# A change to a kernel

A Trainium2 kernel in raw Bass for eight cores. Each change is traced through the code before it is run; then its result is given, and at the end why.

## The inputs

From the reference program:

~~~python
kernel_name = 'mk_seq_preln_d1_jaxref_1024_10f608'
def setup_inputs(seed: int = 0):
    np.random.seed(seed)
    _w = jnp.asarray
    def _L0_attn_setup():
        import jax, jax.numpy as jnp
        import numpy as np
        DIM = 1024
        HEADS = 16
        DHEAD = 64
        INNER = HEADS * DHEAD
        B, N = (1, 2048)
        ROPE_BASE = 10000.0
        LN_EPS = 1e-05
        def rope_tables(seq_len, d, dtype):
            theta = 1.0 / ROPE_BASE ** (jnp.arange(0, d, 2, dtype=dtype) / d)
            pos = jnp.arange(seq_len, dtype=dtype)
            freqs = pos[:, None] * theta[None, :]
            emb = jnp.concatenate([freqs, freqs], axis=-1)
            return (jnp.cos(emb), jnp.sin(emb))
        def apply_rotary(x, cos, sin):
            x1, x2 = (x[..., ::2], x[..., 1::2])
            x_rot = jnp.stack([-x2, x1], axis=-1).reshape(x.shape)
            return x * cos + x_rot * sin
        key = jax.random.key(seed)
        ks = jax.random.split(key, 6)
        x = jax.random.normal(ks[0], (B, N, DIM), dtype=jnp.float32)
        gamma = jnp.ones((DIM,), dtype=jnp.float32)
        Wq = jax.random.normal(ks[1], (DIM, INNER), dtype=jnp.float32) * 0.02
        Wkv = jax.random.normal(ks[2], (DIM, 2 * INNER), dtype=jnp.float32) * 0.02
        W_bilinear = jnp.eye(DHEAD, dtype=jnp.float32)[None] + jax.random.normal(ks[3], (HEADS, DHEAD, DHEAD), dtype=jnp.float32) * 0.02
        Wo = jax.random.normal(ks[4], (INNER, DIM), dtype=jnp.float32) * 0.02
        return {'x': x, 'gamma': gamma, 'Wq': Wq, 'Wkv': Wkv, 'W_bilinear': W_bilinear, 'Wo': Wo}
    _L0_attn_in = _L0_attn_setup()
    def _L0_ffn_setup():
        import jax, jax.numpy as jnp
        import numpy as np
        B, S, D, H, E, K = (4, 1024, 1024, 2048, 8, 2)
        key = jax.random.key(seed)
        ks = jax.random.split(key, 5)
        s = 0.02
        return {'x': jax.random.normal(ks[0], (B, S, D), jnp.float32), 'W1': jax.random.normal(ks[1], (E, H, D), jnp.float32) * s, 'b1': jnp.zeros((E, H), jnp.float32), 'W2': jax.random.normal(ks[2], (E, D, H), jnp.float32) * s, 'b2': jnp.zeros((E, D), jnp.float32), 'Wg': jax.random.normal(ks[3], (E, D), jnp.float32) * s, 'bg': jnp.zeros((E,), jnp.float32)}
    _L0_ffn_in = _L0_ffn_setup()
    _d = {
        "L0_attn_x": _L0_attn_in["x"],
        "L0_attn_gamma": _L0_attn_in["gamma"],
        "L0_attn_Wq": _L0_attn_in["Wq"],
        "L0_attn_Wkv": _L0_attn_in["Wkv"],
        "L0_attn_W_bilinear": _L0_attn_in["W_bilinear"],
        "L0_attn_Wo": _L0_attn_in["Wo"],
        "L0_ffn_W1": _L0_ffn_in["W1"],
        "L0_ffn_b1": _L0_ffn_in["b1"],
        "L0_ffn_W2": _L0_ffn_in["W2"],
        "L0_ffn_b2": _L0_ffn_in["b2"],
        "L0_ffn_Wg": _L0_ffn_in["Wg"],
        "L0_ffn_bg": _L0_ffn_in["bg"],
    }
    _x0 = _d["L0_attn_x"]
    _d["L0_attn_x"] = jax.random.normal(jax.random.fold_in(jax.random.key(seed), 1), (4, 4096, 1024), dtype=_x0.dtype)
    del _x0
    return _d
~~~

## The kernel

This version passes the check below. Parts that the changes do not touch are left out, as marked.

~~~python
import itertools
import numpy as np
import ml_dtypes
from contextlib import ExitStack
import concourse.bass as bass
import concourse.mybir as mybir
from concourse.bass_utils import run_bass_kernel_spmd
F32 = mybir.dt.float32
BF16 = mybir.dt.bfloat16
U32 = mybir.dt.uint32
AF = mybir.ActivationFunctionType
ALU = mybir.AluOpType
AX = mybir.AxisListType
SEQ = 4096
OWN = 2048
D = 1024
# ... lines 17 to 29 left out
VT = 384
SBUF_BYTES = 207 * 1024
class Arena:
    def __init__(self, nc, st):
        self.words = SBUF_BYTES // 4
        self.t = st.enter_context(nc.sbuf_tensor("arena", [128, self.words], F32))
        self.off = 0
        self.marks = []
    def _alloc(self, bytes_pp):
        off = (self.off + 63) // 64 * 64
        assert off + bytes_pp <= SBUF_BYTES, f"arena overflow: {off}+{bytes_pp}"
        self.off = off + bytes_pp
        return off
    def f32(self, cols, rows=128):
        off = self._alloc(cols * 4)
        return self.t[0:rows, off // 4: off // 4 + cols]
    def bf16(self, cols, rows=128):
        off = self._alloc(cols * 2 + (cols * 2) % 4)
        nw = (cols * 2 + 3) // 4
        return self.t[0:rows, off // 4: off // 4 + nw].bitcast(BF16)[:, 0:cols]
    def u32(self, cols):
        return self.f32(cols).bitcast(U32)
    def mark(self):
        self.marks.append(self.off)
    def reset(self):
        self.off = self.marks.pop()
# ... lines 56 to 62 left out
def build_nc():
# ... lines 64 to 67 left out
    wq = dt("wq", [D, D], F32, kind="ExternalInput").ap()
# ... lines 69 to 91 left out
    with ExitStack() as st:
        S = Sems(nc, st)
        A = Arena(nc, st)
        PB = st.enter_context(nc.psum_tensor("PB", [128, 4096], F32))
        pb = [PB[:, i * 512:(i + 1) * 512] for i in range(8)]
        pbT = PB[:, 3584:4096].bitcast(BF16)
        pbU = [PB[:, 3072:3584].bitcast(BF16), pbT]
        pbV = [PB[:, 0:512].bitcast(BF16), PB[:, 512:1024].bitcast(BF16)]
        c_ident = A.bf16(128)
        c_rot = A.bf16(128)
        c_ones128b = A.bf16(128)
        c_onesrow = A.f32(128, rows=1)
        c_wbt = A.bf16(H * DH)
        c_b1 = A.f32(NEXP * (HID // 128))
        c_wg = A.bf16(8 * NEXP)
        c_bg = A.f32(NEXP, rows=1)
        c_identf = A.f32(128)
        c_iota = A.f32(40)
        c_tok = A.u32(16)
        c_tri = A.bf16(128)
        c_gamma = A.f32(8)
        c_eps = A.f32(1)
        c_eps2 = A.f32(1)
# ... lines 115 to 123 stand in the diff
        a_sin = A.bf16(SEQ)
        a_wk = A.bf16(D)
        a_wq = A.bf16(D)
        a_wv = A.bf16(2 * D)
        a_raw = [A.bf16(512) for _ in range(3)]
        a_t1 = [A.bf16(512) for _ in range(3)]
        a_t2 = A.bf16(512)
        a_qr = [A.bf16(512) for _ in range(2)]
# ... lines 132 to 137 stand in the diff
        a_kT = [A.bf16(SEQ) for _ in range(2)]
        a_qT = [A.bf16(OWN) for _ in range(2)]
        v_off = A.off
        a_v = [A.bf16(32 * VT) for _ in range(2)]
        v_end = A.off
        A.off = max(A.off, base + 133 * 1024)
        a_xnT = A.bf16(8 * SEQ).rearrange("p (d t) -> p d t", t=SEQ)
        ao_off = base + 148 * 1024
        assert A.off <= SBUF_BYTES, A.off
        A.off = ao_off
        a_aoT = A.bf16(8 * OWN)
        A.off = p_off
        n_xn = [A.bf16(D) for _ in range(4)]
        n_x = [A.f32(D)]
        assert A.off <= p_off + NP * 2048
        A.off = v_off + 32 * VT * 2
        n_x += [A.f32(D) for _ in range(5)]
        assert A.off <= v_end
        def ones_of(g):
            return a_v[g].rearrange("p (b f) -> p b f", f=192)[:, :, 64:128]
        def values_of(g, i):
            return a_v[g][:, 2 * i * VT:(2 * i + 2) * VT].rearrange(
                "p (b k f) -> p b k f", k=3, f=64)[:, :, 0:3:2, :]
        def units_of(q):
            if q == 0:
                for c in range(8):
                    yield "k", c
                    if c < 4:
# ... lines 166 to 207 stand in the diff
            for kind, i in units_of(q):
                unit_no[q, kind, i] = len(unit_no)
                if kind in "kq":
                    raw_of[len(raw_no)] = (q, kind, i)
# ... lines 212 to 222 stand in the diff
            u = unit_no[q, kind, i]
            bank = pb[6 + u % 2]
            if piece == 0 and u >= 2:
                e.wait_ge(S["fe"], u - 1)
            if kind in "kq":
                w = a_wk if kind == "k" else a_wq
                if piece == 0 and i == 0:
# ... lines 230 to 246 stand in the diff
                                 start=(d == 0), stop=(d == 7))
            elif kind in "rs":
                src = (q, "k" if kind == "r" else "q", i)
                e.wait_ge(S["fe"], unit_no[src] + 1)
                r = e.matmul(bank, c_rot, a_raw[raw_no[src] % 3], start=True, stop=True)
            elif kind == "b":
                e.wait_ge(S["qr"], 4 * q + i + 1)
                e.wait_ge(S["wbs"], 1)
                for hp in range(2):
                    r = e.matmul(bank[hp * 64:hp * 64 + 64, :],
                                 c_wbt[hp * 64:hp * 64 + 64,
                                       (2 * q + hp) * 64:(2 * q + hp + 1) * 64],
                                 a_qr[i % 2][hp * 64:hp * 64 + 64, :], start=True, stop=True)
            elif kind == "n":
                if i < 2:
                    e.wait_ge(S["sqk"], 8 * q + 4 * i + 4)
                else:
                    e.wait_ge(S["sqq"], 4 * q + 4)
                for c in range(4):
                    r = e.matmul(bank[32 * c:32 * c + 32, :], c_ones128b[:, 0:32],
                                 (a_sqq if i == 2 else a_sqk)[c], start=True, stop=True)
            elif kind == "t":
                e.wait_ge(S["km"], q + 1)
                e.transpose(bank[0:1, 0:128], s_nm[:, 3:4], c_identf)
                r = e.transpose(bank[0:1, 128:256], s_nm[:, 2:3], c_identf)
            else:
                e.wait_ge(S["bch"], 10 * q + 10)
                r = e.matmul(bank[:, 0:1], c_onesrow, s_bv[0:1, 10:11], start=True, stop=True)
            if last:
# ... lines 276 to 282 stand in the diff
            g = group_of(q)
            if q % 2 and q < 7 or q == 0:
                e.wait_ge(S["wv"], 16 * (g + 1))
                w3 = a_wv.rearrange("p (d f) -> p d f", d=8)
                e.tensor_tensor(out=w3, in0=w3,
                                in1=c_gamma.unsqueeze(2).broadcast_to((128, 8, 256)),
                                op=ALU.mult).then_inc(S["wvs"], 1)
        def unit_dve(e, q, kind, i):
            u = unit_no[q, kind, i]
            bank = pb[6 + u % 2]
            e.wait_ge(S["fu"], u + 1)
            toks = slice(i * 512, (i + 1) * 512)
            if kind in "kq":
                n = raw_no[q, kind, i]
                if n >= 3:
                    pq, pk, pi = raw_of[n - 3]
                    e.wait_ge(S["fu"], unit_no[pq, "r" if pk == "k" else "s", pi] + 1)
                e.tensor_copy(a_raw[n % 3], bank).then_inc(S["fe"], 1)
                e.wait_ge(S["fe"], u + 1)
                if n == 0:
                    e.wait_ge(S["tcos"], 16)
                e.tensor_tensor(out=a_t1[n % 3], in0=a_raw[n % 3], in1=a_cos[:, toks],
                                op=ALU.mult).then_inc(S["t1"], 1)
            elif kind in "rs":
# ... lines 307 to 309 left out
                e.tensor_tensor(out=a_t2, in0=bank, in1=a_sin[:, toks],
                                op=ALU.mult).then_inc(S["fe"], 1)
                e.wait_ge(S["fe"], u + 1)
                e.wait_ge(S["t1"], n + 1)
                if kind == "r":
# ... lines 315 to 319 left out
                    if i >= 4:
                        e.wait_ge(S["fu"], unit_no[q, "n", 0] + 1)
                    elif q:
                        e.wait_ge(S["fu"], unit_no[q - 1, "n", 1] + 1)
                    e.tensor_tensor(out=a_sqk[i % 4], in0=a_kT[q % 2][:, toks],
                                    in1=a_kT[q % 2][:, toks], op=ALU.mult).then_inc(S["sqk"], 1)
                else:
                    if 4 * q + i >= 2:
                        pq, pi = (4 * q + i - 2) // 4, (4 * q + i - 2) % 4
                        e.wait_ge(S["fu"], unit_no[pq, "b", pi] + 1)
                    e.tensor_tensor(out=a_qr[i % 2], in0=a_t1[n % 3], in1=a_t2,
                                    op=ALU.add).then_inc(S["qr"], 1)
            elif kind == "v":
                g = group_of(q)
                if g >= 2 and i in (0, 8):
                    e.wait_ge(S["av"], 128 * (2 * g - 2))
                if g == 1 and i == 0:
                    e.wait_ge(S["ap"], 32)
                    e.memset(ones_of(1), 1.0)
                e.tensor_copy(values_of(g % 2, i), bank.rearrange(
                    "p (b k f) -> p b k f", k=2, f=64)).then_inc(S["fe"], 1)
            elif kind == "b":
                if q >= 2 and i == 0:
                    e.wait_ge(S["sim"], 128 * (q - 1))
                e.tensor_copy(a_qT[q % 2][:, toks], bank).then_inc(S["fe"], 1)
                e.wait_ge(S["fe"], u + 1)
                if q:
                    e.wait_ge(S["fu"], unit_no[q - 1, "n", 2] + 1)
                e.tensor_tensor(out=a_sqq[i], in0=a_qT[q % 2][:, toks], in1=a_qT[q % 2][:, toks],
                                op=ALU.mult).then_inc(S["sqq"], 1)
            elif kind == "n":
                if q:
                    e.wait_ge(S["fu"], unit_no[q - 1, "t", 0] + 1)
                e.tensor_reduce(s_nm[:, i:i + 1], bank, axis=AX.X, op=ALU.max).then_inc(S["fe"], 1)
                if i == last_n[q]:
                    e.wait_ge(S["fe"], u + 1)
                    e.tensor_tensor(out=s_nm[:, 3:4], in0=s_nm[:, 0:1], in1=s_nm[:, 1:2],
                                    op=ALU.max).then_inc(S["km"], 1)
            elif kind == "t":
                shift_dve(e, q, u, bank)
            else:
                e.tensor_copy(s_bias[:, q:q + 1], bank[:, 0:1]).then_inc(S["fe"], 1)
        def shift_dve(e, q, u, bank):
            def v(k):
                return s_bv[0:1, k:k + 1]
            e.tensor_reduce(s_bv[0:1, 0:2], bank[0:1, 0:256].rearrange("p (k t) -> p k t", k=2),
                            axis=AX.X, op=ALU.max).then_inc(S["fe"], 1)
            e.wait_ge(S["fe"], u + 1)
            e.tensor_tensor(out=v(2), in0=v(0), in1=v(1), op=ALU.mult).then_inc(S["bch"], 1)
# ... lines 369 to 373 left out
                            scalar2=None, op0=ALU.add).then_inc(S["bch"], 1)
            for k in range(2):
                y, done = v(4 + 3 * k), 10 * q + 3 + 3 * k
                e.wait_ge(S["bch"], done)
                e.reciprocal(v(5 + 3 * k), y).then_inc(S["bch"], 1)
                e.wait_ge(S["bch"], done + 1)
                e.scalar_tensor_tensor(out=v(6 + 3 * k), in0=v(5 + 3 * k), scalar=v(2), in1=y,
                                       op0=ALU.mult, op1=ALU.add).then_inc(S["bch"], 1)
                e.wait_ge(S["bch"], done + 2)
                e.tensor_scalar(out=v(7 + 3 * k), in0=v(6 + 3 * k),
                                scalar1=0.5 if k == 0 else -0.5,
                                scalar2=0.0 if k == 0 else SHIFT, op0=ALU.mult,
                                op1=ALU.add).then_inc(S["bch"], 1)
            e.wait_ge(S["bch"], 10 * q + 9)
            e.tensor_copy(v(11), v(10)).then_inc(S["bch"], 1)
# ... lines 389 to 420 stand in the diff
                         in_=PB[:, (t % 4) * 512:(t % 4 + 1) * 512].bitcast(BF16).rearrange(
                             "p (d c) -> p d c", d=8), func=AF.Copy).then_inc(S["xt"], 1)
        def lift_pe(e, t):
            e.wait_ge(S["ap"], t + 1)
            if t >= 4:
                e.wait_ge(S["xt"], t - 3)
            for d in range(8):
                r = e.transpose(
# ... lines 429 to 471 stand in the diff
        def begin_act(e):
# ... lines 473 to 487 stand in the diff
                    e.wait_ge(S["ap"], t - NX + 1)
                e.dma_start(out=n_x[t % NX], in_=x_roll[t * 128:(t + 1) * 128, :]).then_inc(
                    S[f"x{t % NX}"], 16)
        def const_act(e):
            e.dma_start(out=c_ident, in_=identb[:]).then_inc(S["c_ident"], 16)
            e.dma_start(out=c_rot, in_=rotmat[:]).then_inc(S["cs"], 16)
            e.dma_start(out=c_gamma, in_=gamma[:]).then_inc(S["cs"], 16)
            e.dma_start(out=c_ones128b, in_=ones128b[:]).then_inc(S["cs"], 16)
            e.dma_start(out=c_onesrow, in_=onesrow_f[:]).then_inc(S["cs"], 16)
            e.dma_start(out=c_identf, in_=identf[:]).then_inc(S["cs"], 16)
            e.dma_start(out=c_bg, in_=bg[:]).then_inc(S["cs"], 16)
            e.dma_start(out=c_b1, in_=b1c[:]).then_inc(S["cs"], 16)
            e.dma_start(out=c_iota, in_=iotas[:]).then_inc(S["cs"], 16)
            e.dma_start(out=c_tok, in_=toks[:]).then_inc(S["cs"], 16)
            e.dma_start(out=c_tri, in_=trib[:]).then_inc(S["cs"], 16)
            e.dma_start(out=a_cos, in_=costab[:]).then_inc(S["tcos"], 16)
            e.dma_start(out=a_sin, in_=sintab[:]).then_inc(S["tsin"], 16)
# ... lines 505 to 526 stand in the diff
        def scores_pe(e, n):
            p, qc, js = n // 128, n // 32 % 4, n % 32
            if n >= 2:
                e.wait_ge(S["exp"], n - 1)
            if n % 128 == 0:
                e.wait_ge(S["fe"], unit_no[p, "b", 3] + 1)
                e.wait_ge(S["kt"], 8 * p + 8)
            for hp in range(2):
                r = e.matmul(pb[(n % 2) * 2 + hp],
                             a_kT[p % 2][hp * 64:(hp + 1) * 64, js * 128:(js + 1) * 128],
                             a_qT[p % 2][hp * 64:(hp + 1) * 64, qc * 512:(qc + 1) * 512],
                             start=True, stop=True)
            r.then_inc(S["sim"], 1)
# ... lines 540 to 549 stand in the diff
                v0 = js * VT + p % 2 * 192 + hp * 64
                r = e.matmul(pb[4 + hp], a_v[p // 2 % 2][:, v0:v0 + 128],
                             a_p[n % NP][:, hp * 512:(hp + 1) * 512],
                             start=(js == 0), stop=(js == 31))
            r.then_inc(S["av"], 1)
        def values_at(s):
            for c in (s // 32 - 1, s // 32):
                for j in range(32):
                    if c >= 0 and c < 32 and c * 32 + late(j) == s:
                        yield c * 32 + j
        def attn_pe(e):
            for p in range(NPAIR):
                fill = pieces_of(p + 1) if p < 7 else iter(())
                for off in range(128):
                    n = p * 128 + off
# ... lines 565 to 572 stand in the diff
                    values_pe(e, k)
        def attn_act(e):
            e.preload_act_table(AF.Exp)
            for n in range(1024):
                p = n // 128
                if n % 128 == 0:
                    e.wait_ge(S["fe"], unit_no[p, "z", 0] + 1)
                e.wait_ge(S["sim"], n + 1)
                if n >= NP:
# ... lines 582 to 592 stand in the diff
                    e.wait_ge(S["fu"], unit_no[7, "z", 0] + 1)
            else:
# ... lines 595 to 605 stand in the diff
                    weights_dve(e, p + 1)
# ... lines 607 to 625 stand in the diff
            e.wait_ge(S["ao0"], 16 * 14)
            e.wait_ge(S["ao1"], 16 * 14)
            for p in range(7):
                e.dma_start(out=a_aoT[:, p * OWN:(p + 1) * OWN], in_=aod[p]).then_inc(
                    S["aol"], 16)
        def warm_burst(e, n=24):
            for _ in range(n):
                e.matmul(pb[7][0:1, :], c_ones128b[0:1, 0:1], c_wbt[0:1, 0:512],
                         start=True, stop=True)
        with nc.Block("attn") as blk:
            def sp(e):
                begin_sp(e)
                attn_sp(e)
            def pool(e):
                e.dma_start(out=c_wbt, in_=wbt2[:]).then_inc(S["wbt"], 16)
                weights_pool(e, 0)
# ... lines 642 to 660 left out
        assert A.off == base
# ... lines 662 to 665 left out
        b_off = A.off
        f_w1[1] = A.bf16(8 * HID)
        f_w2[1] = A.bf16(16 * D)
        c_off = A.off
# ... lines 670 to 674 left out
        f_y = [A.f32(D) for _ in range(NY)]
        f_b2 = [A.f32(D) for _ in range(2)]
        f_tok = [A.u32(NJ) for _ in range(2)]
        f_wsel = [A.f32(NJ) for _ in range(2)]
# ... lines 679 to 692 left out
        f_du = [A.u32(16) for _ in range(2)]
        f_cnt = A.f32(2)
        f_flag = A.u32(1)
        f_st = [A.f32(12) for _ in range(2)]
        f_mv = [A.f32(2) for _ in range(2)]
        f_sd = [A.f32(2) for _ in range(2)]
        end_off = A.off
        A.off = b_off
# ... lines 701 to 704 left out
        f_tT = [A.bf16(D) for _ in range(2)]
        assert A.off <= c_off
        A.off = c_off
        r_x = [A.f32(D) for _ in range(4)]
        assert A.off <= ao_off and end_off - 4096 >= ao_off + 2 * 8 * OWN or True
        A.off = b_off + 33280
        g_lnT = A.bf16(8 * OWN)
        g_res = [A.f32(D) for _ in range(16)]
        assert A.off <= SBUF_BYTES, A.off
# ... lines 714 to 716 left out
        A.off = max(A.off, end_off)
        g_comb = A.f32(128)
        g_comb2 = A.f32(128)
        assert A.off <= SBUF_BYTES, A.off
        tok4 = f_ix.rearrange("p (m e) -> p m e", e=8)
        mx3 = f_mx.rearrange("p (m e) -> p m e", e=8)
        def oproj_pe(e, m):
            for oh in range(2):
# ... lines 725 to 727 left out
                for c in range(8):
                    r = e.matmul(pb[n % 4],
# ... lines 730 to 741 left out
        def gate_pe(e, m):
# ... lines 743 to 745 left out
            for d in range(8):
                e.matmul(pb[4][:, m * 8:(m + 1) * 8], f_tT[m % 2][:, d * 128:(d + 1) * 128],
                         c_wg[:, d * 8:(d + 1) * 8], start=(d == 0), stop=False)
            e.matmul(pb[4][:, m * 8:(m + 1) * 8], c_onesrow, c_bg, start=False,
                     stop=True).then_inc(S["gate"], 1)
        def place_pe(e, g):
# ... lines 752 to 754 left out
            po = pb[5][:, g * 32:(g + 1) * 32]
# ... lines 756 to 760 left out
            for t in range(3):
                m = 4 * g + t
                r = e.matmul(pb[5][:, (m + 1) * 8:(g + 1) * 32].rearrange(
# ... lines 764 to 766 left out
            if g == 3:
                for m in range(16):
                    r = e.matmul(pb[5][:, 128:136], c_ones128b, f_ms[:, m * 8:(m + 1) * 8],
# ... lines 770 to 785 left out
        def res_dve(e, m):
            e.wait_ge(S[f"rx{m % 4}"], 16 * (m // 4 + 1))
            for oh in range(2):
                n = m * 2 + oh
                e.wait_ge(S["omm"], n + 1)
                e.tensor_tensor(out=r_x[m % 4][:, oh * 512:(oh + 1) * 512],
                                in0=r_x[m % 4][:, oh * 512:(oh + 1) * 512],
                                in1=pb[n % 4], op=ALU.add).then_inc(S["oev"], 1)
            for oh in range(2):
                e.wait_ge(S["oev"], m * 2 + oh + 1)
                e.bn_stats(f_st[m % 2][:, oh * 6:oh * 6 + 6],
# ... lines 797 to 800 left out
            e.bn_aggr(f_mv[m % 2], f_st[m % 2]).then_inc(S["lag"], 1)
        def apply_dve(e, m):
            e.wait_ge(S["lsq"], m + 1)
            e.reciprocal(f_sd[m % 2][:, 1:2], f_sd[m % 2][:, 0:1]).then_inc(S["lrc"], 1)
            e.wait_ge(S["lrc"], m + 1)
            e.tensor_scalar(out=f_xr[:, m, 0:D], in0=r_x[m % 4], scalar1=f_mv[m % 2][:, 0:1],
                            scalar2=f_sd[m % 2][:, 1:2], op0=ALU.subtract,
                            op1=ALU.mult).then_inc(S["lap"], 1)
        def top_dve(e, m):
            sl = slice(m * 8, (m + 1) * 8)
            e.wait_ge(S["gate"], m + 1)
            e.tensor_copy(f_lg[:, sl], pb[4][:, sl]).then_inc(S["glg"], 1)
# ... lines 813 to 820 left out
        def choose_dve(e, g):
            m0, c0 = 4 * g, 32 * g
            csl = slice(c0, c0 + 32)
# ... lines 824 to 837 left out
        def weigh_dve(e, g):
            m0 = 4 * g
            w1c, w2c = slice(m0, m0 + 4), slice(16 + m0, 20 + m0)
# ... lines 841 to 844 left out
            e.reciprocal(f_w[:, w1c], f_ex[:, m0:m0 + 4]).then_inc(S["gw"], 1)
            e.wait_ge(S["gw"], 4 * g + 2)
            e.tensor_tensor(out=f_w[:, w2c], in0=f_w[:, w1c], in1=f_dl[:, m0:m0 + 4],
                            op=ALU.mult).then_inc(S["gw"], 1)
# ... lines 849 to 853 left out
        def place_dve(e, g):
            m0, csl = 4 * g, slice(32 * g, 32 * g + 32)
            e.wait_ge(S["gpl"], g + 1)
            e.tensor_tensor(out=f_p2, in0=pb[5][:, csl], in1=c_iota[:, 8:40],
                            op=ALU.add).then_inc(S["gps"], 1)
            e.wait_ge(S["gps"], g + 1)
            for k, mk in enumerate((f_m1, f_m2)):
                n = g * 2 + k
                e.tensor_tensor(out=f_pr, in0=f_p2, in1=mk[:, csl], op=ALU.mult).then_inc(
# ... lines 863 to 869 left out
        def count_dve(e):
            e.wait_ge(S["gpl"], 4)
            e.tensor_reduce(f_cnt[:, 0:1], pb[5][:, 128:136], axis=AX.X, op=ALU.max).then_inc(
# ... lines 873 to 895 left out
        def pre_act(e):
            for s in range(16 + 8):
                if s == 0 or (s >= 8 and s % 4 == 0 and s < 16):
                    e.preload_act_table(AF.Sqrt)
                if s < 16:
# ... lines 901 to 903 left out
                    e.activation(out=f_sd[s % 2][:, 0:1], in_=f_mv[s % 2][:, 1:2], func=AF.Sqrt,
                                 bias=c_eps).then_inc(S["lsq"], 1)
                if 2 <= s < 18:
# ... lines 907 to 910 left out
                    e.activation(out=f_tT[m % 2], in_=pbU[m % 2], func=AF.Copy).then_inc(
# ... lines 912 to 929 left out
        def pre_pool(e):
# ... lines 931 to 933 left out
            e.wait_ge(S["fill"], 16 * NEXP)
# ... lines 935 to 1002 left out
        def turn_slots_act(e, ex, j):
# ... lines 1004 to 1007 left out
            e.activation(out=f_xT.rearrange("p (d c) -> p d c", d=8)[
                :, :, j * 128:(j + 1) * 128],
                in_=pbV[k % 2].rearrange("p (d c) -> p d c", d=8),
                func=AF.Copy).then_inc(S["xev"], 1)
        def slots_act(e):
            for j in range(NJ):
                turn_slots_act(e, 0, j)
            for ex in range(NEXP):
                for g in range(2):
                    for hf in range(16):
# ... lines 1018 to 1021 left out
                        e.activation(out=f_hT[:, hf * CAP + g * HC:hf * CAP + (g + 1) * HC],
                                     in_=pb[n % 4][:, 0:HC], func=AF.Relu,
                                     bias=c_b1[:, ex * 16 + hf:ex * 16 + hf + 1]).then_inc(
# ... lines 1025 to 1027 left out
        def slots_pe(e):
            for j in range(NJ):
                turn_slots_pe(e, 0, j)
            for ex in range(NEXP):
# ... lines 1032 to 1034 left out
                for g in range(2):
                    for hf in range(16):
# ... lines 1037 to 1039 left out
                        for d in range(8):
                            r = e.matmul(
                                pb[n % 4][:, 0:HC],
# ... lines 1043 to 1047 left out
                for j in range(NJ):
                    e.wait_ge(S["h"], ex * 32 + (16 if (j + 1) * 128 <= HC else 32))
                    for oh in range(2):
# ... lines 1051 to 1053 left out
                        for hf in range(16):
                            r = e.matmul(
                                pb[4 + k % 4],
# ... lines 1057 to 1060 left out
                    if ex + 1 < NEXP:
# ... lines 1062 to 1064 left out
                        elif j in (2, 3):
                            turn_slots_pe(e, ex + 1, 2 * j - 3)
                            turn_slots_pe(e, ex + 1, 2 * j - 2)
        def slots_dve(e):
            for ex in range(NEXP):
# ... lines 1070 to 1074 left out
                e.scalar_tensor_tensor(out=f_wtmp, in0=f_rowt[:, :, 1], scalar=float(ex),
                                       in1=f_rowt[:, :, 2], op0=ALU.is_equal,
                                       op1=ALU.mult).then_inc(S["wt"], 1)
# ... lines 1078 to 1081 left out
                for j in range(NJ):
# ... lines 1083 to 1085 left out
                    for oh in range(2):
                        k = t * 2 + oh
                        e.wait_ge(S["ymm"], k + 1)
                        e.tensor_tensor(out=f_y[t % NY][:, oh * 512:(oh + 1) * 512],
                                        in0=f_b2[ex % 2][:, oh * 512:(oh + 1) * 512],
                                        in1=pb[4 + k % 4], op=ALU.add).then_inc(S["ya"], 1)
                    e.wait_ge(S["wsel"], ex + 1)
                    e.wait_ge(S["ya"], 2 * t + 2)
                    e.tensor_scalar(out=f_y[t % NY], in0=f_y[t % NY],
                                    scalar1=f_wsel[ex % 2][:, j:j + 1], scalar2=None,
                                    op0=ALU.mult).then_inc(S["yb"], 1)
# ... lines 1097 to 1120 left out
        def dense_act(e):
            for ex in range(NEXP):
                for tc in range(4):
                    for hf in range(16):
# ... lines 1125 to 1128 left out
                        e.activation(out=g_hT[:, hf * 512:(hf + 1) * 512], in_=pb[hf % 4],
                                     func=AF.Relu,
                                     bias=c_b1[:, ex * 16 + hf:ex * 16 + hf + 1]).then_inc(
                                         S["dh"], 1)
        def dense_pe(e):
# ... lines 1134 to 1141 left out
            for ex in range(NEXP):
# ... lines 1143 to 1146 left out
                for tc in range(4):
                    for hf in range(16):
# ... lines 1149 to 1151 left out
                        elif n == 0:
                            e.wait_ge(S["dlev"], 16)
                        for d in range(8):
                            r = e.matmul(
                                pb[hf % 4],
# ... lines 1157 to 1163 left out
                    elif tc == 0:
                        e.wait_ge(S["wa2"], 16)
                    for m4 in range(4):
                        m = tc * 4 + m4
                        for oh in range(2):
# ... lines 1169 to 1172 left out
                            for hf in range(16):
                                r = e.matmul(
                                    pb[b],
# ... lines 1176 to 1179 left out
        def dense_dve(e):
# ... lines 1181 to 1183 left out
            e.tensor_tensor(out=by_tile(g_comb), in0=by_tile(f_m1), in1=w1b, op=ALU.mult)
            e.tensor_tensor(out=by_tile(g_comb2), in0=by_tile(f_m2), in1=w2b,
                            op=ALU.mult).then_inc(S["dc"], 1)
# ... lines 1187 to 1196 left out
            for ex in range(NEXP):
                for m in range(16):
                    for oh in range(2):
# ... lines 1200 to 1207 left out
                        e.tensor_tensor(out=g_t[:, oh * 512:(oh + 1) * 512],
                                        in0=g_b2[ex % 2][:, oh * 512:(oh + 1) * 512],
                                        in1=pb[4 + (m * 2 + oh) % 4],
                                        op=ALU.add).then_inc(S["dyb"], 1)
                        e.wait_ge(S["dyb"], k + 1)
                        e.scalar_tensor_tensor(
# ... lines 1214 to 1217 left out
                            op0=ALU.mult, op1=ALU.add).then_inc(S["dyev"], 1)
# ... lines 1219 to 1263 left out
def _host_constants():
# ... lines 1265 to 1276 left out
    return dict(costab=bf(cosfm), sintab=bf(sinfm), identb=bf(identb),
                rotmat=bf(rot), ones128b=bf(np.ones((128, 128), np.float32)),
                onesrow_f=np.ones((1, 128), np.float32),
# ... lines 1280 to 1285 left out
                trib=bf(np.triu(np.ones((128, 128), np.float32), 1)))
# ... lines 1287 to 1291 left out
def make_in_maps(L0_attn_x, L0_attn_gamma, L0_attn_Wq, L0_attn_Wkv, L0_attn_W_bilinear,
                 L0_attn_Wo, L0_ffn_W1, L0_ffn_b1, L0_ffn_W2, L0_ffn_b2, L0_ffn_Wg,
                 L0_ffn_bg):
    C = np.ascontiguousarray
    x = np.asarray(L0_attn_x, dtype=np.float32)
    consts = _host_constants()
    A = np.asarray(L0_attn_W_bilinear, np.float32).transpose(0, 2, 1)
    wb_half = C(A.transpose(1, 0, 2).reshape(64, H * DH))
    wbt2 = np.concatenate([wb_half, wb_half], axis=0)
    shared = dict(
        gamma=C(np.asarray(L0_attn_gamma, np.float32).reshape(8, 128).T),
        wq=C(np.asarray(L0_attn_Wq, np.float32)),
# ... lines 1304 to 1322 left out
    for core in range(8):
# ... lines 1324 to 1328 left out
        own_sl = slice(o * OWN, (o + 1) * OWN)
        oth_sl = slice((1 - o) * OWN, (2 - o) * OWN)
# ... lines 1331 to 1344 left out
    for core in range(8):
# ... lines 1346 to 1348 left out
~~~

## The check

Each version is built for the chip and then run in the instruction-level simulator with its race detector on. The run must end, and the outputs must be finite and agree with the reference within bounds. A version can fail by a data race, a semaphore race, a deadlock, NaN or inf, wrong values, a read of memory that it has not written, or a refusal by the build. The simulator fills memory that was never written with NaN and refuses most reads of bytes that still belong to an earlier tile.

## Change 1, to the kernel above

~~~diff
--- before.py
+++ after.py
@@ -115,9 +115,9 @@
         s_bias = A.f32(NPAIR)
         s_nm = A.f32(4)
         s_bv = A.f32(16, rows=1)
-        n_st = [A.f32(12) for _ in range(2)]
-        n_mv = [A.f32(2) for _ in range(2)]
-        n_rs = [A.f32(3) for _ in range(2)]
+        n_st = [A.f32(12) for _ in range(4)]
+        n_mv = [A.f32(2) for _ in range(4)]
+        n_rs = [A.f32(3) for _ in range(4)]
         A.mark()
         base = A.off
         a_cos = A.bf16(SEQ)
@@ -132,6 +132,7 @@
         a_sqk = [A.bf16(512) for _ in range(4)]
         a_sqq = [A.bf16(512) for _ in range(4)]
         a_rec = A.f32(512)
+        a_av = A.f32(512)
         a_ao = [A.bf16(512) for _ in range(2)]
         p_off = A.off
         a_p = [A.bf16(1024) for _ in range(NP)]
@@ -166,42 +167,38 @@
                         yield "q", c
                     if c == 4:
                         yield "n", 0
-                    yield "v", 2 * c
                     yield "r", c
                     if c < 4:
                         yield "s", c
-                    yield "v", 2 * c + 1
-                    if c < 4:
                         yield "b", c
                     if c == 5:
                         yield "n", 2
                 yield "n", 1
-            else:
-                v0 = 0 if q % 2 else 8
-                for c in range(8):
-                    yield "k", c
-                    if c:
-                        yield "r", c - 1
-                    if q < 7:
-                        yield "v", v0 + c
-                    if c == 4:
-                        yield "n", 0
-                yield "q", 0
-                yield "r", 7
-                yield "q", 1
-                yield "s", 0
-                yield "n", 1
-                yield "q", 2
-                yield "s", 1
-                yield "b", 0
-                yield "q", 3
-                yield "s", 2
-                yield "b", 1
-                yield "s", 3
-                yield "b", 2
-                yield "b", 3
-                yield "n", 2
+                yield "t", 0
+                yield "z", 0
+                return
+            v0 = 0 if q % 2 else 8
+            v = [("v", v0 + c) for c in range(8 if q < 7 else 0)]
+            yield from (("q", 0), ("q", 1), ("s", 0), ("q", 2), ("s", 1), ("b", 0), ("q", 3),
+                        ("s", 2), ("b", 1), ("k", 0), ("s", 3), ("b", 2))
+            for c in range(1, 8):
+                yield "k", c
+                yield "r", c - 1
+                if c == 1:
+                    yield "b", 3
+                if c == 2:
+                    yield "n", 2
+                if c == 4:
+                    yield "n", 0
+                if c % 2:
+                    yield from v[c // 2:c // 2 + 1]
+            yield from v[4:5]
+            yield "r", 7
+            yield from v[5:6]
+            yield "n", 1
+            yield from v[6:7]
             yield "t", 0
+            yield from v[7:8]
             yield "z", 0
         unit_no, raw_no, raw_of, last_n = {}, {}, {}, {}
         for q in range(NPAIR):
@@ -212,11 +209,19 @@
                     raw_no[q, kind, i] = len(raw_no)
                 if kind == "n":
                     last_n[q] = i
+        def pieces_in(kind):
+            return 8 if kind in "kqv" else 1
         def pieces_of(q):
             for kind, i in units_of(q):
-                n = 4 if kind in "kqv" else 1
-                for piece in range(n):
-                    yield kind, i, piece, piece == n - 1
+                for piece in range(pieces_in(kind)):
+                    yield kind, i, piece, piece == pieces_in(kind) - 1
+        def piece_count(q):
+            return sum(1 for _ in pieces_of(q))
+        def pieces_due(q, off):
+            if off < FIRST:
+                return 0
+            n, span = piece_count(q), 128 - FIRST
+            return (off - FIRST + 1) * n // span - (off - FIRST) * n // span
         def group_of(q):
             return (q + 1) // 2
         def piece_pe(e, q, kind, i, piece, last):
@@ -230,17 +235,15 @@
                     e.wait_ge(S["wsc"], 2 * q + 2)
                 if piece == 0 and q == 0:
                     e.wait_ge(S["xt"], 4 * i + 4)
-                for d in (2 * piece, 2 * piece + 1):
-                    r = e.matmul(bank, w[:, d * 128:(d + 1) * 128],
-                                 a_xnT[:, d, i * 512:(i + 1) * 512], start=(d == 0), stop=(d == 7))
+                r = e.matmul(bank, w[:, piece * 128:(piece + 1) * 128],
+                             a_xnT[:, piece, i * 512:(i + 1) * 512],
+                             start=(piece == 0), stop=(piece == 7))
             elif kind == "v":
                 g = group_of(q)
-                tile, half = 2 * i + piece // 2, piece % 2
+                tile = 2 * i + piece // 4
                 if piece == 0 and i in (0, 8):
                     e.wait_ge(S["wvs"], g + 1)
-                if piece == 0 and q == 0:
-                    e.wait_ge(S["xt"], 2 * i + 2)
-                for d in range(4 * half, 4 * half + 4):
+                for d in (piece % 4 * 2, piece % 4 * 2 + 1):
                     r = e.matmul(bank[:, (tile % 2) * 256:(tile % 2 + 1) * 256],
                                  a_xnT[:, d, tile * 128:(tile + 1) * 128],
                                  a_wv[:, d * 256:(d + 1) * 256],
@@ -276,7 +279,7 @@
                 r.then_inc(S["fu"], 1)
         def weights_dve(e, q):
             gam = c_gamma.unsqueeze(2).broadcast_to((128, 8, 128))
-            for k, (w, name) in enumerate(((a_wk, "wk"), (a_wq, "wq"))):
+            for k, (w, name) in enumerate(((a_wq, "wq"), (a_wk, "wk"))):
                 e.wait_ge(S[name], 16 * (q + 1))
                 w3 = w.rearrange("p (d f) -> p d f", d=8)
                 e.tensor_tensor(out=w3, in0=w3, in1=gam, op=ALU.mult).then_inc(S["wsc"], 1)
@@ -389,32 +392,32 @@
         NX = 6
         def norm_dve(e, t):
             e.wait_ge(S[f"x{t % NX}"], 16 * (t // NX + 1))
-            e.bn_stats(n_st[t % 2][:, 0:6], n_x[t % NX][:, 0:512])
-            e.bn_stats(n_st[t % 2][:, 6:12], n_x[t % NX][:, 512:1024]).then_inc(S["nst"], 1)
+            e.bn_stats(n_st[t % 4][:, 0:6], n_x[t % NX][:, 0:512])
+            e.bn_stats(n_st[t % 4][:, 6:12], n_x[t % NX][:, 512:1024]).then_inc(S["nst"], 1)
             e.wait_ge(S["nst"], t + 1)
-            e.bn_aggr(n_mv[t % 2], n_st[t % 2]).then_inc(S["nag"], 1)
+            e.bn_aggr(n_mv[t % 4], n_st[t % 4]).then_inc(S["nag"], 1)
         def scale_dve(e, t):
-            rs = n_rs[t % 2]
+            rs = n_rs[t % 4]
             e.wait_ge(S["nsq"], t + 1)
-            if t >= 2:
-                e.wait_ge(S["ap"], t - 1)
+            if t >= 4:
+                e.wait_ge(S["ap"], t - 3)
             e.reciprocal(rs[:, 1:2], rs[:, 0:1]).then_inc(S["nrc"], 1)
             e.wait_ge(S["nrc"], t + 1)
-            e.scalar_tensor_tensor(out=rs[:, 2:3], in0=n_mv[t % 2][:, 0:1], scalar=-1.0,
+            e.scalar_tensor_tensor(out=rs[:, 2:3], in0=n_mv[t % 4][:, 0:1], scalar=-1.0,
                                    in1=rs[:, 1:2], op0=ALU.mult, op1=ALU.mult).then_inc(
                                        S["nnb"], 1)
         def root_act(e, t):
             e.wait_ge(S["nag"], t + 1)
-            if t >= 2:
-                e.wait_ge(S["nrc"], t - 1)
-            e.activation(out=n_rs[t % 2][:, 0:1], in_=n_mv[t % 2][:, 1:2], func=AF.Sqrt,
+            if t >= 4:
+                e.wait_ge(S["nrc"], t - 3)
+            e.activation(out=n_rs[t % 4][:, 0:1], in_=n_mv[t % 4][:, 1:2], func=AF.Sqrt,
                          scale=1.0 + EPS, bias=c_eps2).then_inc(S["nsq"], 1)
         def apply_act(e, t):
             e.wait_ge(S["nnb"], t + 1)
             if t >= 4:
                 e.wait_ge(S["nlt"], t - 3)
             e.activation(out=n_xn[t % 4], in_=n_x[t % NX], func=AF.Identity,
-                         scale=n_rs[t % 2][:, 1:2], bias=n_rs[t % 2][:, 2:3]).then_inc(S["ap"], 1)
+                         scale=n_rs[t % 4][:, 1:2], bias=n_rs[t % 4][:, 2:3]).then_inc(S["ap"], 1)
         def keep_act(e, t):
             e.wait_ge(S["nlt"], t + 1)
             e.activation(out=a_xnT[:, :, t * 128:(t + 1) * 128],
@@ -429,43 +432,78 @@
                     PB[:, (t % 4) * 512:(t % 4 + 1) * 512].bitcast(BF16)[:, d * 128:(d + 1) * 128],
                     n_xn[t % 4][:, d * 128:(d + 1) * 128], c_ident)
             r.then_inc(S["nlt"], 1)
-        def chunk_of(c):
-            n = 0
-            for kind, i in units_of(0):
-                if kind == "k":
-                    n = i
-                if n == c and kind not in "tz" and (kind, i) != ("n", 1):
-                    yield kind, i
+        def first_values_pe(e, j):
+            if j == 0:
+                e.wait_ge(S["wvs"], 1)
+            e.wait_ge(S["xt"], 2 * j + 2)
+            if j >= 2:
+                e.wait_ge(S["v0e"], j - 1)
+            for tile in (2 * j, 2 * j + 1):
+                for d in range(8):
+                    r = e.matmul(pb[4 + j % 2][:, (tile % 2) * 256:(tile % 2 + 1) * 256],
+                                 a_xnT[:, d, tile * 128:(tile + 1) * 128],
+                                 a_wv[:, d * 256:(d + 1) * 256], start=(d == 0), stop=(d == 7))
+            r.then_inc(S["v0"], 1)
+        def first_values_act(e, j):
+            e.wait_ge(S["v0"], j + 1)
+            if j == 0:
+                e.wait_ge(S["ones"], 1)
+            e.activation(out=values_of(0, j), in_=pb[4 + j % 2].rearrange(
+                "p (b k f) -> p b k f", k=2, f=64), func=AF.Copy).then_inc(S["v0e"], 1)
+        def units_after(t):
+            c, k = (t - 6) // 4, (t - 6) % 4
+            if c < 0 or c > 7:
+                return
+            if k == 0:
+                yield "k", c
+                if c < 4:
+                    yield "q", c
+                if c == 4:
+                    yield "n", 0
+            if k == 1:
+                yield "r", c
+            if k == 2 and c < 4:
+                yield "s", c
+            if k == 3 and c < 4:
+                yield "b", c
+            if k == 3 and c == 5:
+                yield "n", 2
+        def values_after(t):
+            c, k = (t - 6) // 4, (t - 6) % 4
+            if 0 <= c < 8 and k % 2:
+                yield 2 * c + k // 2
+        LAST = 38
         def begin_pe(e):
             e.wait_ge(S["c_ident"], 16)
-            for c in range(9):
-                for t in range(4 * c, 4 * c + 4 if c < 8 else 0):
-                    lift_pe(e, t)
-                for kind, i in chunk_of(c - 1) if c else ():
-                    if (c, kind) == (1, "k"):
-                        e.wait_ge(S["cs"], 16 * NCS)
-                    for piece in range(4 if kind in "kqv" else 1):
-                        piece_pe(e, 0, kind, i, piece, piece == 3 or kind not in "kqv")
+            for t in range(LAST):
+                if 1 <= t < 33:
+                    lift_pe(e, t - 1)
+                if t == 6:
+                    e.wait_ge(S["cs"], 16 * NCS)
+                for kind, i in units_after(t):
+                    for piece in range(pieces_in(kind)):
+                        piece_pe(e, 0, kind, i, piece, piece == pieces_in(kind) - 1)
+                for j in values_after(t):
+                    first_values_pe(e, j)
             for kind, i in (("n", 1), ("t", 0), ("z", 0)):
                 piece_pe(e, 0, kind, i, 0, True)
         def begin_dve(e):
             e.memset(c_eps, EPS)
             e.memset(c_eps2, EPS * EPS).then_inc(S["eps"], 1)
-            e.memset(ones_of(0), 1.0).then_inc(S["ones"], 1)
-            for c in range(9):
-                for t in range(4 * c, 4 * c + 4 if c < 8 else 0):
+            for t in range(LAST):
+                if t < 32:
                     norm_dve(e, t)
-                    if t % 4:
-                        scale_dve(e, t - 1)
-                if c == 0:
+                if 1 <= t < 33:
+                    scale_dve(e, t - 1)
+                if t == 2:
+                    e.memset(ones_of(0), 1.0).then_inc(S["ones"], 1)
+                if t == 5:
                     e.wait_ge(S["cs"], 16 * NCS)
                     weights_dve(e, 0)
                     e.wait_ge(S["wbt"], 16)
                     e.tensor_scalar(out=c_wbt, in0=c_wbt, scalar1=0.125, scalar2=None,
                                     op0=ALU.mult).then_inc(S["wbs"], 1)
-                if c < 8:
-                    scale_dve(e, 4 * c + 3)
-                for kind, i in chunk_of(c - 1) if c else ():
+                for kind, i in units_after(t):
                     unit_dve(e, 0, kind, i)
             for kind, i in (("n", 1), ("t", 0), ("z", 0)):
                 unit_dve(e, 0, kind, i)
@@ -473,15 +511,15 @@
             const_act(e)
             e.preload_act_table(AF.Sqrt)
             e.wait_ge(S["eps"], 1)
-            for s in range(34):
-                if 1 <= s < 33:
-                    apply_act(e, s - 1)
-                if s >= 2:
-                    keep_act(e, s - 2)
-                if s < 32:
-                    root_act(e, s)
-            e.wait_ge(S["cs"], 16 * NCS)
-            e.wait_ge(S["wbt"], 16)
+            for t in range(LAST + 1):
+                if t < 32:
+                    root_act(e, t)
+                if 1 <= t < 33:
+                    apply_act(e, t - 1)
+                if 2 <= t < 34:
+                    keep_act(e, t - 2)
+                for j in values_after(t - 1):
+                    first_values_act(e, j)
         def begin_sp(e):
             for t in range(32):
                 if t >= NX:
@@ -505,22 +543,24 @@
         NCS = 10
         def weights_pool(e, q):
             if q:
+                e.wait_ge(S["fu"], unit_no[q - 1, "q", 3] + 1)
+            e.dma_start(out=a_wq.rearrange("p (d f) -> p d f", d=8),
+                        in_=wq[:, q * 128:(q + 1) * 128].rearrange(
+                            "(d p) f -> p d f", p=128)).then_inc(S["wq"], 16)
+            if q:
                 e.wait_ge(S["fu"], unit_no[q - 1, "k", 7] + 1)
             e.dma_start(out=a_wk.rearrange("p (d f) -> p d f", d=8),
                         in_=wkv[:, q * 128:(q + 1) * 128].rearrange(
                             "(d p) f -> p d f", p=128)).then_inc(S["wk"], 16)
             g = group_of(q)
             if q % 2 and q < 7 or q == 0:
-                if g:
+                if g >= 2:
                     e.wait_ge(S["fu"], unit_no[2 * g - 2, "v", 15] + 1)
+                elif g == 1:
+                    e.wait_ge(S["v0"], 16)
                 e.dma_start(out=a_wv.rearrange("p (d f) -> p d f", d=8),
                             in_=wkv[:, D + g * 256:D + (g + 1) * 256].rearrange(
                                 "(d p) f -> p d f", p=128)).then_inc(S["wv"], 16)
-            if q:
-                e.wait_ge(S["fu"], unit_no[q - 1, "q", 3] + 1)
-            e.dma_start(out=a_wq.rearrange("p (d f) -> p d f", d=8),
-                        in_=wq[:, q * 128:(q + 1) * 128].rearrange(
-                            "(d p) f -> p d f", p=128)).then_inc(S["wq"], 16)
         FIRST = 6
         def late(j):
             return 5 + j * 28 // 31
@@ -540,10 +580,10 @@
         def values_pe(e, n):
             p, js = n // 128, n % 32
             e.wait_ge(S["exp"], n + 1)
-            if n % 128 == 0:
-                g = p // 2
-                e.wait_ge(S["fe"], unit_no[2 * g, "v", 15] + 1)
-                e.wait_ge(S["ones"], 1)
+            if n == 0:
+                e.wait_ge(S["v0e"], 16)
+            elif n % 256 == 0:
+                e.wait_ge(S["fe"], unit_no[p, "v", 15] + 1)
             for hp in range(2):
                 if js == 0 and n:
                     e.wait_ge(S["aev"], 2 * (n // 32 - 1) + hp + 1)
@@ -565,8 +605,8 @@
                     scores_pe(e, n)
                     for k in values_at(n):
                         values_pe(e, k)
-                    if off >= FIRST:
-                        for piece in itertools.islice(fill, 1):
+                    if p < 7:
+                        for piece in itertools.islice(fill, pieces_due(p + 1, off)):
                             piece_pe(e, p + 1, *piece)
             for n in (1024, 1025):
                 for k in values_at(n):
@@ -582,11 +622,20 @@
                     e.wait_ge(S["av"], n - NP + 1)
                 e.activation(out=a_p[n % NP], in_=PB[:, (n % 2) * 1024:(n % 2 + 1) * 1024],
                              func=AF.Exp, bias=s_bias[:, p:p + 1]).then_inc(S["exp"], 1)
-        def divide_dve(e, c):
+        def divide_dve(e, c, k):
             p, qc = c // 4, c % 4
-            e.wait_ge(S["av"], 32 * (c + 1))
-            e.reciprocal(a_rec[0:64, :], pb[4][64:128, :])
-            e.reciprocal(a_rec[64:128, :], pb[5][0:64, :]).then_inc(S["rec"], 1)
+            if k == 0:
+                e.wait_ge(S["av"], 32 * (c + 1))
+                e.tensor_copy(a_rec[0:64, :], pb[4][64:128, :])
+                e.tensor_copy(a_av[0:64, :], pb[4][0:64, :]).then_inc(S["aev"], 1)
+                e.tensor_copy(a_rec[64:128, :], pb[5][0:64, :])
+                e.tensor_copy(a_av[64:128, :], pb[5][64:128, :]).then_inc(S["aev"], 1)
+                return
+            part = slice((k - 1) * 128, k * 128)
+            e.wait_ge(S["aev"], 2 * c + 2)
+            e.reciprocal(a_rec[:, part], a_rec[:, part]).then_inc(S["rec"], 1)
+            if k < 4:
+                return
             if p == 7:
                 dst = a_aoT[:, 7 * OWN + qc * 512:7 * OWN + (qc + 1) * 512]
                 if qc == 0:
@@ -595,11 +644,8 @@
                 dst = a_ao[c % 2]
                 if c >= 2:
                     e.wait_ge(S[f"ao{c % 2}"], 16 * (c // 2))
-            e.wait_ge(S["rec"], c + 1)
-            for hp in range(2):
-                hs = slice(hp * 64, hp * 64 + 64)
-                e.tensor_tensor(out=dst[hs, :], in0=a_rec[hs, :], in1=pb[4 + hp][hs, :],
-                                op=ALU.mult).then_inc(S["aev"], 1)
+            e.wait_ge(S["rec"], 4 * c + 4)
+            e.tensor_tensor(out=dst, in0=a_av, in1=a_rec, op=ALU.mult).then_inc(S["quo"], 1)
         def attn_dve(e):
             for p in range(NPAIR):
                 if p < 7:
@@ -607,19 +653,21 @@
                 fill = pieces_of(p + 1) if p < 7 else iter(())
                 for off in range(128):
                     n = p * 128 + off
-                    if n > 32 and n % 32 == 1:
-                        divide_dve(e, n // 32 - 1)
-                    if off >= FIRST:
-                        for kind, i, piece, last in itertools.islice(fill, 1):
+                    if n > 32 and n % 32 in (1, 2, 3, 4, 5):
+                        divide_dve(e, n // 32 - 1, n % 32 - 1)
+                    if p < 7:
+                        for kind, i, piece, last in itertools.islice(
+                                fill, pieces_due(p + 1, off)):
                             if last:
                                 unit_dve(e, p + 1, kind, i)
-            divide_dve(e, 31)
+            for k in range(5):
+                divide_dve(e, 31, k)
         def attn_sp(e):
             for ex in range(NEXP):
                 e.dma_start(out=xbuf[ex * OWN:ex * OWN + CAP, :],
                             in_=blank[:]).then_inc(S["fill"], 16)
             for c in range(28):
-                e.wait_ge(S["aev"], 2 * c + 2)
+                e.wait_ge(S["quo"], c + 1)
                 e.dma_start(out=aod[c // 4][:, c % 4 * 512:(c % 4 + 1) * 512],
                             in_=a_ao[c % 2]).then_inc(S[f"ao{c % 2}"], 16)
             e.wait_ge(S["fu"], unit_no[7, "z", 0] + 1)
~~~

### Trace

1. Hunks in order.
- Constants: `n_st`, `n_mv`, `n_rs` go from 2 to 4 buffers.
- Arena: new `a_av`, 2048 bytes a partition.
- `units_of`: pair 0 loses its "v" units; later pairs run q first.
- `pieces_in`, `pieces_due`: k, q and v have 8 pieces, spread over offs 6 to 127.
- `piece_pe`: one d per k/q piece, two per v piece.
- `weights_dve`, `weights_pool`: wq before wk; wv group 1 waits on `v0`.
- Norm functions: slots `% 4`.
- New `first_values_pe` and `first_values_act`: banks 4 and 5, semaphores `v0`, `v0e`.
- `begin_*`: one step loop, `LAST = 38`.
- `values_pe`: new waits. `divide_dve`: five parts, semaphore `quo`.

2. Does the space hold? Bytes before `a_p`: cos and sin 16384, wk/wq/wv 8192, raw and t1 6144, t2 1024, qr 2048, sqk and sqq 8192, rec 2048, av 2048, ao 2048: 48128. After `a_p`: kT 16384, qT 8192, v 49152. Without `a_p` that is 121856. `NP` is in a left-out line. The passing code's 133*1024 = 136192 equals the old sum with NP = 8. With 8, the new `v_end` is 138240 past the first aligned offset. Constants sum to 5440, the norm buffers to 768, so `a_cos` starts at 6208. 6208 + 138240 + 65536 = 209984, below 211968. NP = 9 would give 212032 and trip the assert, so a small risk rests on the unseen constant. `ao_off` is base + 148K, above `v_end` at about 135K, so `a_aoT` still overlaps only `a_xnT`. Later regions shift by 384 bytes; their totals cannot be formed.

3. Does the execution order of pair 0 match `unit_no`? List: k c, q c, (n0 at c=4), r, s, b, (n2 at c=5), finally n1, t, z. `units_after(t)`: t=6 gives k0, q0; t=7 r0; t=8 s0; t=9 b0; t=22 k4, n0; t=29 n2; t=34 k7; t=35 r7. Same order, and 38 steps reach c=7, k=3 (t=37). PE and DVE both use it, so `fu` and `fe` stay aligned.

4. Can the start deadlock? PE step t lifts tile t-1, waiting `ap` ≥ t. ACT applies tile t-1 in its step t, after `nnb` t, which DVE gives in step t before its units. DVE's scale waits `nsq` t, from ACT step t-1. ACT's keep(t-2) waits `nlt` t-1, from PE step t-1. k c at t = 4c+6 waits `xt` 4c+4, kept at ACT step 4c+5. DVE units of step t wait for no PE step after t. Every edge goes to an earlier step or an earlier point of the same step. DVE's t=5 waits are for DMAs with no dependency on these loops; the `cs` DMAs number ten, equal to NCS.

5. Norm slots. `bn_aggr` at t overwrites `n_mv` of t-4. DVE had waited `nsq` ≥ t-1 in scale(t-2), so root t-4 is finished. `n_rs` column 0 is guarded by `nrc` t-3, and columns 1 and 2 by `ap` t-3: each means tile t-4 is done. `n_x` is still released by `ap`, which follows the DVE statistics.

6. First values. PE j=0 at t=7 waits `wvs` 1 and `xt` 2; j=1 at t=9 waits `xt` 4; j=2 waits `v0e` 1, so bank 4 is empty; j=15 at t=37 waits `v0e` 14. ACT handles `values_after(t - 1)` up to t=38, so j=15 is covered. The two column groups in a bank follow one another, so the second `start` clears bits of a finished group only. Lifts use banks 0–3 and units 6–7: no conflict. Shapes are [128,4,2,64] on both sides, three free dims; ScalarE may read PSUM and write bf16 to SBUF.

7. Was the `ones` wait on PE needed? The line is gone, but ACT waits `ones` before its first copy and PE waits `e.wait_ge(S["v0e"], 16)` at n=0. The order passes through ACT. That wait also guards banks 4 and 5 before attention writes them. For n=256, 512, 768 it waits on `unit_no[p, "v", 15]`, which exists for even p; odd p uses the same group.

8. New order for q ≥ 1. Raw numbers: q0..q3 = 0..3, k0 = 4, k1 = 5, k2 = 6, k3 = 7. q3 needs s0, k0 needs s1, k1 needs s2, k2 needs s3, k3 needs r0: all precede. `a_qr`: s2 needs b0, s3 needs b1: both precede. n2 after b3 wants `sqq` 4q+4: present. n0 at c=4 comes after r3, with `sqk` 8q+4; r4 waits n0's `fu`, and r4 comes at c=5. n1 follows r7. `last_n` is 1, and n0's and n2's `fe` are already counted. b0 waits `sim` 128(q-1), true before p = q-1 begins its fill.

9. Pieces. q=1 has 96 + 64 + 21 = 181 over 122 offs; `pieces_due` telescopes from 0 to 181, so none is left over. q=7 has 117. PE and DVE slice equally. For v, piece 0..3 is tile 2i with d 0..7, piece 4..7 the next tile; k/q has start at piece 0 and stop at 7.

10. Weights. The pool issues wq, wk, wv, each waiting for the last reader: q3 and k7 of q-1; wv group 1 `v0` 16, group 2 v15 of q=2, group 3 v15 of q=4. The start of p waits for DMAs released during p-1's fill, so no cycle. PE's first q unit waits `wsc` 2q+2, covering both weights. v0 of group 2 on DVE waits `av` 256; late(31) = 33 puts that at off 1 of p=2, before FIRST = 6. That wait also covers ACT's earlier write of `a_v[0]`.

11. Divide. Part 0 waits `av` 32(c+1), reached on PE at step 32(c+1)+1, the same n at which DVE calls it. The first `aev` follows both bank 4 reads, the second both bank 5 reads, and PE's js=0 waits 2c+1 and 2c+2 at step +5. Does the reciprocal read a stale `a_rec`? `e.wait_ge(S["aev"], 2 * c + 2)` closes it for `a_av` also. Four reciprocals give `rec` 4c+4 before the product. SP takes `quo` c+1, and `a_ao` reuse waits on its DMA. c=28 still waits for z7 before `a_aoT`; c=31 runs all five parts. Both product inputs begin at partition 0.

12. Did anything use the old counts? `aev` no longer means the quotient is written, and `rec` reaches 128. Outside `divide_dve`, the printed readers are `values_pe` and `attn_sp`, both consistent. Output-projection waits and the end of the attn block are left out, as is `Sems`, which must provide `v0`, `v0e` and `quo`. ACT's dropped `cs` and `wbt` waits have no printed ACT reader inside attention.

13. Forecast: no fault appears in the printed lines. The riskiest new access is attention's first write of bank 4 and read of `a_v[0]`, closed by `e.wait_ge(S["v0e"], 16)`. The remaining risk is unseen: `NP`, and later waits on `aev`. A pass is expected.

Verdict before the run: it passes the check (chance of passing: 85 in 100).

### Result

The version failed with a data race.

~~~text
RaceCondition: Single-core race (core 0)
WRITE(arena) without proper synchronization with prior op READ(arena) which is DVE instruction #1125, but this WRITE is only synchronized with DVE instructions through #1124.
Prior Instruction I-15316 : DVE TensorTensor out=[dt.bfloat16@arena_set+26656:[[105984, 128], [1, 512]]] in=[dt.float32@arena_set+12560:[[52992, 128], [1, 512]], dt.float32@arena_set+12048:[[52992, 128], [1, 512]]] op=AluOpType.mult  update:S[s_quo]++1
Current Instruction I-15318 : DVE TensorCopy out=[dt.float32@arena_set+12048:[[52992, 64], [1, 512]]] in=[dt.float32@PB_set+264192:[[4096, 64], [1, 512]]] 
~~~

## Trying a fix

The message names two DVE instructions. I-15316 is the product in `divide_dve`, reading `a_rec` (word 12048) and `a_av` (12560) and writing `a_ao[1]`. I-15318 is the next chunk's first copy, into `a_rec`. With one instruction between them and an `a_ao[1]` output, this is c = 27 followed by c = 28. The order established ends at #1124, the fourth reciprocal, through `rec`. Only `quo` signals the product, #1125, and DVE never waits for it. In earlier pairs, waits inside `unit_dve` came between chunks; pair 7 has no fill, so 28 to 31 are exposed as well. The change set it off by dropping the product's `aev` increment and copying before anything waits for the product. Part 0 needs `quo` at c before its copies; that one place protects `a_rec` and `a_av` for every chunk.

~~~diff
--- before.py
+++ after.py
@@ -627,4 +627,6 @@
             if k == 0:
                 e.wait_ge(S["av"], 32 * (c + 1))
+                if c:
+                    e.wait_ge(S["quo"], c)
                 e.tensor_copy(a_rec[0:64, :], pb[4][64:128, :])
                 e.tensor_copy(a_av[0:64, :], pb[4][0:64, :]).then_inc(S["aev"], 1)
~~~

Products 0 to c-1 give exactly c counts of `quo`, so the wait orders both sets of copies after the last read of `a_rec` and `a_av`. All those products precede it in DVE's own program, and none needs a later instruction, so no deadlock arises. Space is unchanged. SP's waits for `quo` keep their counts. The remaining risk lies after attention, in left-out waits that may have relied on `aev` or on the old offsets. Chance of passing: 87 in 100.

The patched version passed the check.

The run confirms that ordering part 0 after the earlier quotients removes the reported race, and that no other fault shows in the rest of the check; the patched version was not run on a chip. The patch cures the fault. It gives up only the chance for part 0 to start before the previous product has signalled. A wait for `quo` at c + 1 placed after the product, at the end of part 4, would also protect both buffers.

## Why change 1 failed

The rule is the checker's, from the message: a write must be ordered after an earlier read of the same bytes, even on one engine. In the kernel before the change, both products of a block incremented `aev`, PE's `values_pe` waited for that before the next block, and DVE's wait on `av` brought the order back.

On a chip the harm is unsettled. The Trainium skill's VectorE page reports stale data for a read after a write with no semaphore, while this is a write after a read. The PSUM page makes the ScalarE, VectorE and GpSimd queues strict FIFO, and a block of PE work lies between one block's copies and the next block's, so harm looks unlikely.

The trace in hindsight. Step 11 went wrong. It checked `a_rec` and `a_av` only within one c ("Does the reciprocal read a stale `a_rec`?") and, for reuse, the banks and `a_ao` but not these two. The rewrite of the two scratch buffers by the next c was never tested.

Step 12 noted "`aev` no longer means the quotient is written" but called the printed readers, `values_pe` and `attn_sp`, both consistent. For `values_pe` it checked the banks and missed the order that had passed through that wait back to DVE. Following c=27 to c=28, with `fill` being `iter(())` for p=7, shows the gap.

The arithmetic recounts correctly: 181 and 117 pieces, and 209984 bytes against 211968 if `NP` is 8. Step 13's "no fault appears in the printed lines" was also false, since every line that makes this race is printed. The risks step 13 ranked, `NP` and later `aev` waits, were not what failed.

To carry over. When a semaphore increment moves from a buffer's last reader to an earlier instruction, recheck the buffer's next overwrite, including orders that came back through another engine. Test it at a trip where no filler work adds waits of its own.
